# Reordering of the first chunk's key transposes and evacuation, and of the prologue preparation steps, in the main unit loop

A Trainium2 kernel in Tile, reviewed for correctness before it was run.

## The reference

~~~python
import numpy as np
import jax
import jax.numpy as jnp
def _softmax(x, axis=-1):
    return jax.nn.softmax(x, axis=axis)
def _gelu(x):
    return jax.nn.gelu(x, approximate=True)
def _silu(x):
    return jax.nn.silu(x)
def _sigmoid(x):
    return jax.nn.sigmoid(x)
def _layernorm(x, axis=-1, eps=1e-05):
    m = jnp.mean(x, axis=axis, keepdims=True)
    v = jnp.var(x, axis=axis, keepdims=True)
    return (x - m) / jnp.sqrt(v + eps)
def _scatter_add(tgt, idx, src, axis=0):
    return tgt.at[idx].add(src)
def _segment_sum(src, seg, n):
    return jax.ops.segment_sum(src, seg, n)
kernel_name = 'mk_prb_d1_jaxref_r4_4aa810'
def setup_inputs(seed: int=0):
    np.random.seed(seed)
    _w = jnp.asarray
    def _L0_attn_setup():
        import jax, jax.numpy as jnp
        import numpy as np
        B, S, HID = (1, 1024, 512)
        NH, D = (16, 128)
        RATIO, TOPK, WIN = (4, 8, 128)
        ROPE_DIM = D // 2
        EPS = 1e-06
        NEG = -1e+30
        def rmsnorm(x, w):
            return x * jax.lax.rsqrt(jnp.mean(x * x, axis=-1, keepdims=True) + EPS) * w
        def apply_rope(x, pos):
            half = ROPE_DIM // 2
            inv = 1.0 / 10000.0 ** (jnp.arange(half, dtype=x.dtype) * (2.0 / ROPE_DIM))
            ang = pos.astype(x.dtype)[:, None] * inv[None, :]
            cos, sin = (jnp.cos(ang), jnp.sin(ang))
            x1, x2, rest = (x[..., :half], x[..., half:ROPE_DIM], x[..., ROPE_DIM:])
            return jnp.concatenate([x1 * cos - x2 * sin, x1 * sin + x2 * cos, rest], axis=-1)
        key = jax.random.key(seed)
        ks = jax.random.split(key, 16)
        n = jax.random.normal
        s = 0.02
        return {'hidden_states': n(ks[0], (B, S, HID), jnp.float32), 'Wq': n(ks[1], (HID, NH * D)) * s, 'bq': jnp.zeros((NH * D,)), 'Wcmp': n(ks[2], (HID, 1)) * s, 'bcmp': jnp.zeros((1,)), 'Wk': n(ks[3], (HID, D)) * s, 'bk': jnp.zeros((D,)), 'Wv': n(ks[4], (HID, D)) * s, 'bv': jnp.zeros((D,)), 'Wlk': n(ks[5], (HID, NH * D)) * s, 'blk': jnp.zeros((NH * D,)), 'Wlv': n(ks[6], (HID, NH * D)) * s, 'blv': jnp.zeros((NH * D,)), 'qn_w': jnp.ones((D,)), 'kn_w': jnp.ones((D,)), 'Wo': n(ks[7], (NH * D, HID)) * s, 'bo': jnp.zeros((HID,))}
    _L0_attn_in = _L0_attn_setup()
    def _L0_ffn_setup():
        import jax, jax.numpy as jnp
        import numpy as np
        FP8 = jnp.float8_e4m3fn
        key = jax.random.key(seed)
        k1, k2 = jax.random.split(key)
        input1 = jax.random.normal(k1, (2, 1024, 512), dtype=jnp.float32)
        input2 = jax.random.normal(k2, (512, 512), dtype=jnp.float32)
        scale = jnp.array(0.5, dtype=jnp.float32)
        scale1 = jnp.array(0.5, dtype=jnp.float32)
        return {'input1': input1, 'input2': input2, 'scale': scale, 'scale1': scale1}
    _L0_ffn_in = _L0_ffn_setup()
    _d = {'L0_attn_hidden_states': _L0_attn_in['hidden_states'], 'L0_attn_Wq': _L0_attn_in['Wq'], 'L0_attn_bq': _L0_attn_in['bq'], 'L0_attn_Wcmp': _L0_attn_in['Wcmp'], 'L0_attn_bcmp': _L0_attn_in['bcmp'], 'L0_attn_Wk': _L0_attn_in['Wk'], 'L0_attn_bk': _L0_attn_in['bk'], 'L0_attn_Wv': _L0_attn_in['Wv'], 'L0_attn_bv': _L0_attn_in['bv'], 'L0_attn_Wlk': _L0_attn_in['Wlk'], 'L0_attn_blk': _L0_attn_in['blk'], 'L0_attn_Wlv': _L0_attn_in['Wlv'], 'L0_attn_blv': _L0_attn_in['blv'], 'L0_attn_qn_w': _L0_attn_in['qn_w'], 'L0_attn_kn_w': _L0_attn_in['kn_w'], 'L0_attn_Wo': _L0_attn_in['Wo'], 'L0_attn_bo': _L0_attn_in['bo'], 'L0_ffn_input2': _L0_ffn_in['input2'], 'L0_ffn_scale': _L0_ffn_in['scale'], 'L0_ffn_scale1': _L0_ffn_in['scale1']}
    _x0 = _d['L0_attn_hidden_states']
    _d['L0_attn_hidden_states'] = jax.random.normal(jax.random.fold_in(jax.random.key(seed), 1), (4, 1024, 512), dtype=_x0.dtype)
    del _x0
    return _d
def reference(L0_attn_hidden_states, L0_attn_Wq, L0_attn_bq, L0_attn_Wcmp, L0_attn_bcmp, L0_attn_Wk, L0_attn_bk, L0_attn_Wv, L0_attn_bv, L0_attn_Wlk, L0_attn_blk, L0_attn_Wlv, L0_attn_blv, L0_attn_qn_w, L0_attn_kn_w, L0_attn_Wo, L0_attn_bo, L0_ffn_input2, L0_ffn_scale, L0_ffn_scale1):
    def _L0_attn_ref(hidden_states, Wq, bq, Wcmp, bcmp, Wk, bk, Wv, bv, Wlk, blk, Wlv, blv, qn_w, kn_w, Wo, bo):
        import jax, jax.numpy as jnp
        import numpy as np
        B, S, HID = (1, 1024, 512)
        NH, D = (16, 128)
        RATIO, TOPK, WIN = (4, 8, 128)
        ROPE_DIM = D // 2
        EPS = 1e-06
        NEG = -1e+30
        def rmsnorm(x, w):
            return x * jax.lax.rsqrt(jnp.mean(x * x, axis=-1, keepdims=True) + EPS) * w
        def apply_rope(x, pos):
            half = ROPE_DIM // 2
            inv = 1.0 / 10000.0 ** (jnp.arange(half, dtype=x.dtype) * (2.0 / ROPE_DIM))
            ang = pos.astype(x.dtype)[:, None] * inv[None, :]
            cos, sin = (jnp.cos(ang), jnp.sin(ang))
            x1, x2, rest = (x[..., :half], x[..., half:ROPE_DIM], x[..., ROPE_DIM:])
            return jnp.concatenate([x1 * cos - x2 * sin, x1 * sin + x2 * cos, rest], axis=-1)
        Bq, Sq, _ = hidden_states.shape
        C = Sq // RATIO
        scale = 1.0 / jnp.sqrt(jnp.float32(D))
        pos = jnp.arange(Sq)
        q = (hidden_states @ Wq + bq).reshape(Bq, Sq, NH, D).transpose(0, 2, 1, 3)
        q = apply_rope(rmsnorm(q, qn_w), pos)
        w_log = (hidden_states @ Wcmp + bcmp).reshape(Bq, C, RATIO)
        w_cmp = jax.nn.softmax(w_log, axis=-1)
        entries = jnp.einsum('bcr,bcrh->bch', w_cmp, hidden_states.reshape(Bq, C, RATIO, HID))
        block_ends = jnp.arange(1, C + 1) * RATIO - 1
        ck = apply_rope(rmsnorm(entries @ Wk + bk, kn_w), block_ends)
        cv = entries @ Wv + bv
        sc = jnp.einsum('bhsd,bcd->bhsc', q, ck) * scale
        causal = block_ends[None, None, None, :] <= pos[None, None, :, None]
        sc = jnp.where(causal, sc, NEG)
        tv, ti = jax.lax.top_k(sc, TOPK)
        sel = (tv > NEG / 2).astype(sc.dtype)
        m = jnp.max(tv, axis=-1, keepdims=True)
        e = jnp.exp(tv - m) * sel
        pw = e / jnp.maximum(e.sum(axis=-1, keepdims=True), 1e-09)
        v_g = cv[jnp.arange(Bq)[:, None, None, None], ti]
        ctx_sparse = jnp.einsum('bhsk,bhskd->bhsd', pw, v_g)
        lk = apply_rope(rmsnorm((hidden_states @ Wlk + blk).reshape(Bq, Sq, NH, D).transpose(0, 2, 1, 3), kn_w), pos)
        lv = (hidden_states @ Wlv + blv).reshape(Bq, Sq, NH, D).transpose(0, 2, 1, 3)
        nc = Sq // WIN
        qc = q.reshape(Bq, NH, nc, WIN, D)
        def windowize(x):
            prev = jnp.pad(x, ((0, 0), (0, 0), (WIN, 0), (0, 0)))[:, :, :-WIN].reshape(Bq, NH, nc, WIN, D)
            cur = x.reshape(Bq, NH, nc, WIN, D)
            return jnp.concatenate([prev, cur], axis=3)
        kw, vw = (windowize(lk), windowize(lv))
        i = jnp.arange(WIN)[:, None]
        j = jnp.arange(2 * WIN)[None, :]
        rel = i + WIN - j
        band = (rel >= 0) & (rel <= WIN)
        kpos_ok = jnp.arange(nc)[:, None, None] * WIN - WIN + j[None] >= 0
        mask = band[None] & kpos_ok
        sl = jnp.einsum('bhcqd,bhckd->bhcqk', qc, kw) * scale
        sl = jnp.where(mask[None, None], sl, NEG)
        pl = jax.nn.softmax(sl, axis=-1)
        ctx_local = jnp.einsum('bhcqk,bhckd->bhcqd', pl, vw).reshape(Bq, NH, Sq, D)
        merged = (ctx_sparse + ctx_local) * 0.5
        out = merged.transpose(0, 2, 1, 3).reshape(Bq, Sq, NH * D) @ Wo + bo
        return out
    def _L0_ffn_ref(input1, input2, scale, scale1):
        import jax, jax.numpy as jnp
        import numpy as np
        FP8 = jnp.float8_e4m3fn
        q1 = (input1 * scale).astype(FP8)
        q2 = (input2 * scale1).astype(FP8)
        d1 = q1.astype(jnp.float32) * (1.0 / scale)
        d2 = q2.astype(jnp.float32) * (1.0 / scale1)
        return jnp.einsum('bmk,kn->bmn', d1, d2)
    x = L0_attn_hidden_states
    xn = _layernorm(x, axis=-1)
    x = x + _L0_attn_ref(xn, L0_attn_Wq, L0_attn_bq, L0_attn_Wcmp, L0_attn_bcmp, L0_attn_Wk, L0_attn_bk, L0_attn_Wv, L0_attn_bv, L0_attn_Wlk, L0_attn_blk, L0_attn_Wlv, L0_attn_blv, L0_attn_qn_w, L0_attn_kn_w, L0_attn_Wo, L0_attn_bo) + _L0_ffn_ref(xn, L0_ffn_input2, L0_ffn_scale, L0_ffn_scale1)
    return x
_drawn_inputs = setup_inputs
def setup_inputs(seed=0):
    import zlib
    import numpy as np
    out = dict(_drawn_inputs(seed))
    spreads = {'L0_attn_bq': (0.0, 0.8),
     'L0_attn_bk': (0.0, 0.8),
     'L0_attn_bv': (0.0, 0.8),
     'L0_attn_blk': (0.0, 0.8),
     'L0_attn_blv': (0.0, 0.8),
     'L0_attn_qn_w': (1.0, 0.6),
     'L0_attn_kn_w': (1.0, 0.6),
     'L0_attn_bo': (0.0, 0.8)}
    factors = {'L0_attn_Wq': 8.0,
     'L0_attn_Wcmp': 8.0,
     'L0_attn_Wk': 8.0,
     'L0_attn_Wv': 8.0,
     'L0_attn_Wlk': 8.0,
     'L0_attn_Wlv': 8.0,
     'L0_attn_Wo': 8.0}
    for name, (base, spread) in spreads.items():
        noise = np.random.default_rng([zlib.crc32(name.encode()), seed]).standard_normal(out[name].shape)
        drawn = base * np.exp(spread * noise) if base else spread * noise
        out[name] = jnp.asarray(drawn.astype(out[name].dtype))
    for name, factor in factors.items():
        out[name] = (out[name] * factor).astype(out[name].dtype)
    return out
~~~

## The kernel before

This version passed the check below.

~~~python
import math
from contextlib import ExitStack
import numpy as np
import concourse.bass as bass
import concourse.tile as tile
from concourse import mybir
from concourse.bass import ds, ts
from concourse.masks import make_identity
from concourse._compat import with_exitstack
F32 = mybir.dt.float32
BF16 = mybir.dt.bfloat16
U32 = mybir.dt.uint32
AF = mybir.ActivationFunctionType
ALU = mybir.AluOpType
AX = mybir.AxisListType
P = 128
D = 128
RATIO = 4
ROPE = 64
HALF = ROPE // 2
BLK = 32
NB = P // BLK
EPS_LN = 1e-5
EPS_RMS = 1e-6
NEG = -1e30
TAKEN = 3e38
TAKEN_FROM = 1e38
FP8_MIN_NORMAL = 2.0**-6
FP8_OVERFLOW = 1.1 * 2.0**119
@with_exitstack
def kernel_body(
    ctx: ExitStack,
    tc: tile.TileContext,
    hidden: bass.AP,
    Wq: bass.AP,
    bq: bass.AP,
    Wcmp: bass.AP,
    bcmp: bass.AP,
    Wk: bass.AP,
    bk: bass.AP,
    Wv: bass.AP,
    bv: bass.AP,
    Wlk: bass.AP,
    blk: bass.AP,
    Wlv: bass.AP,
    blv: bass.AP,
    qn_w: bass.AP,
    kn_w: bass.AP,
    Wo: bass.AP,
    bo: bass.AP,
    input2: bass.AP,
    scale: bass.AP,
    scale1: bass.AP,
    rope: bass.AP,
    rows: bass.AP,
    out: bass.AP,
):
    nc = tc.nc
    B, S, HID = hidden.shape
    NH = Wq.shape[1] // D
    KK = HID // P
    NCH = S // P
    NU = NH // 2
    NE = P // RATIO
    NT = B * NCH
    NN = NT * NU
    assert S // RATIO <= 2 * P and NU == 8 and HID == 512
    const = ctx.enter_context(tc.tile_pool(name="const", bufs=1))
    work = ctx.enter_context(tc.tile_pool(name="work", bufs=2))
    dram = ctx.enter_context(tc.tile_pool(name="dram", bufs=2, space=bass.MemoryType.DRAM))
    psum = ctx.enter_context(tc.tile_pool(name="psum", bufs=2, space=bass.MemoryType.PSUM))
    def blocks(v):
        return v.rearrange("p (b i) -> p b i", i=BLK)
    def scratch(name, shape=(P, 512), dtype=F32):
        return work.tile(list(shape), dtype, tag="scratch", name=name, bufs=2)
    def pp(name):
        return psum.tile([P, 512], F32, tag="pp", name=name, bufs=2)
    ctx.enter_context(tc.manual_schedule())
    x_tiles, angles = {}, {}
    def load_x(t, purpose):
        b, c = divmod(t, NCH)
        xt = work.tile([P, HID], F32, tag="x", name=f"x_{purpose}_{t}")
        nc.sync.dma_start(xt, hidden[b, ts(c, P), :])
        x_tiles[purpose, t] = xt
    def load_angles(t):
        c = t % NCH
        cs = work.tile([P, ROPE], F32, tag="cs", name=f"cs_{t}")
        nc.sync.dma_start(cs, rope[ts(c, P), :])
        cse = work.tile([NE, ROPE], F32, tag="cse", name=f"cse_{t}")
        nc.sync.dma_start(
            cse, rope.rearrange("(n r) f -> n r f", r=RATIO)[ts(c, NE), RATIO - 1, :]
        )
        angles[t] = (cs, cse)
    wqk_sb = [const.tile([P, KK, 512], F32, name=f"wqk_{u}") for u in range(NU)]
    wlv_sb = [const.tile([P, KK, 256], F32, name=f"wlv_{u}") for u in range(NU)]
    wo_sb = [const.tile([P, 2, HID], F32, name=f"wo_{u}") for u in range(NU)]
    def load_wqk(u, engine):
        for i, w in enumerate((Wq, Wlk)):
            engine.dma_start(
                wqk_sb[u][:, :, ts(i, 256)], w[:, ts(u, 256)].rearrange("(k p) n -> p k n", p=P)
            )
    def load_wlv(u, engine):
        engine.dma_start(wlv_sb[u], Wlv[:, ts(u, 256)].rearrange("(k p) n -> p k n", p=P))
    def load_wo(u, engine):
        engine.dma_start(wo_sb[u], Wo[ts(u, 256), :].rearrange("(h p) n -> p h n", p=P))
    wkv_sb = const.tile([P, KK, 2 * D + 1], F32, name="wkv_sb")
    bias_f = work.tile([P, 1024], F32, tag="probT", name="bias_f", bufs=1)[0:BLK, 0:512]
    bkv_sb = const.tile([NE, 2 * D], F32, name="bkv_sb")
    norm_w = const.tile([P, 2, D], F32, name="norm_w")
    bcmp_sb = const.tile([P, 1], F32, name="bcmp_sb")
    scales = const.tile([P, 2], F32, name="scales")
    blv_n = work.tile([P, 2, P], F32, tag="cT", name="blv_n", bufs=1)[0:NH, 0, :]
    load_x(0, "norm")
    nc.vector.memset(bias_f, 0.0)
    nc.scalar.dma_start(bias_f[0:NU, 0:256], bq.rearrange("(u n) -> u n", u=NU))
    nc.scalar.dma_start(bias_f[0:NU, 256:512], blk.rearrange("(u n) -> u n", u=NU))
    load_wqk(0, nc.sync)
    with nc.allow_non_contiguous_dma(reason="512 words once"):
        nc.scalar.dma_start(
            wkv_sb[:, :, 2 * D : 2 * D + 1], Wcmp.rearrange("(k p) o -> p k o", p=P)
        )
    nc.sync.dma_start(wkv_sb[:, :, 0:D], Wk.rearrange("(k p) n -> p k n", p=P))
    nc.sync.dma_start(wkv_sb[:, :, D : 2 * D], Wv.rearrange("(k p) n -> p k n", p=P))
    nc.scalar.dma_start(norm_w[:, 0, :], qn_w.partition_broadcast(P))
    nc.scalar.dma_start(norm_w[:, 1, :], kn_w.partition_broadcast(P))
    nc.scalar.dma_start(bcmp_sb, bcmp.partition_broadcast(P))
    load_wqk(1, nc.sync)
    load_angles(0)
    nc.scalar.dma_start(bkv_sb[:, 0:D], bk.partition_broadcast(NE))
    nc.scalar.dma_start(bkv_sb[:, D : 2 * D], bv.partition_broadcast(NE))
    load_x(1, "norm")
    load_wqk(2, nc.sync)
    load_wlv(0, nc.sync)
    load_wlv(1, nc.sync)
    load_wlv(2, nc.sync)
    load_angles(1)
    def late_loads():
        nc.scalar.dma_start(blv_n, blv.rearrange("(h d) -> h d", h=NH))
        nc.scalar.dma_start(scales[:, 0:1], scale.partition_broadcast(P))
        nc.scalar.dma_start(scales[:, 1:2], scale1.partition_broadcast(P))
    bias_b = const.tile([P, 512], BF16, name="bias_b")
    nc.vector.memset(bias_b, 0.0)
    nhalf = const.tile([P, 4], F32, name="nhalf")
    nc.vector.memset(nhalf, -0.5)
    logits = const.tile([P, BLK], F32, name="logits")
    nc.vector.memset(logits, 0.0)
    picks = const.tile([P, NE], F32, name="picks")
    ident = const.tile([P, P], F32, name="ident")
    make_identity(nc, ident)
    inv = const.tile([P, 1], F32, name="inv")
    sel = const.tile([P, NU], BF16, name="sel")
    mask_b = const.tile([P, 2 * P + NE], BF16, name="mask_b")
    bo_sb = const.tile([P, HID], F32, name="bo_sb")
    blvT = const.tile([P, NH], F32, name="blvT")
    def small_constants():
        nc.vector.tensor_scalar(
            norm_w[:, 0, :], norm_w[:, 0, :], 1.0 / math.sqrt(D), None, ALU.mult
        )
        part = work.tile([P, 1024], F32, tag="probB", name="part", bufs=1).bitcast(BF16)
        part = part[0:BLK, 0:512]
        nc.vector.tensor_copy(bias_b[0:BLK, :], bias_f)
        nc.vector.tensor_tensor(bias_f, bias_f, bias_b[0:BLK, :], ALU.subtract)
        nc.vector.tensor_copy(part, bias_f)
        nc.vector.tensor_copy(bias_b[BLK : 2 * BLK, :], part)
        nc.vector.tensor_tensor(bias_f, bias_f, part, ALU.subtract)
        nc.vector.tensor_copy(bias_b[2 * BLK : 3 * BLK, :], bias_f)
        nc.vector.tensor_tensor(
            sel, ident[:, 0:NU], ident[:, BLK : BLK + NU], ALU.add
        )
        nc.vector.tensor_tensor(
            sel, sel, ident[:, 2 * BLK : 2 * BLK + NU], ALU.add
        )
    def pick_tokens():
        nc.gpsimd.memset(picks, 1.0)
        for base, step, mult in ((0, -RATIO, 1), (RATIO - 1, RATIO, -1)):
            nc.gpsimd.affine_select(
                out=picks,
                in_=picks,
                compare_op=ALU.is_ge,
                fill=0.0,
                base=base,
                pattern=[[step, NE]],
                channel_multiplier=mult,
            )
    def masks():
        mask_f = scratch("mask_f")
        nc.gpsimd.memset(mask_f[:, 0 : 2 * P + NE], 0.0)
        for cols, step, base, mult in (
            (ds(0, P), 1, 0, -1),
            (ds(P, P), -1, 0, 1),
            (ds(2 * P, NE), -RATIO, 1 - RATIO, 1),
        ):
            n = NE if step == -RATIO else P
            nc.gpsimd.affine_select(
                out=mask_f[:, cols],
                in_=mask_f[:, cols],
                compare_op=ALU.is_ge,
                fill=NEG,
                base=base,
                pattern=[[step, n]],
                channel_multiplier=mult,
            )
        nc.vector.tensor_copy(mask_b, mask_f[:, 0 : 2 * P + NE])
    def late_constants():
        nc.scalar.dma_start(bo_sb, bo.partition_broadcast(P))
        nc.vector.tensor_tensor(inv, scales[:, 0:1], scales[:, 1:2], ALU.mult)
        nc.vector.reciprocal(inv, inv)
        bp = pp("blvT_ps")
        nc.tensor.transpose(bp[:, 0:NH], blv_n, ident[:NH, :NH])
        nc.scalar.activation(blvT, bp[:, 0:NH], AF.Copy, scale=0.5)
    first_row = {}
    def load_first_row(u):
        row = work.tile([P, 1024], F32, tag="probB", name=f"first_row_{u}", bufs=1)[:, 0:512]
        for i, w in enumerate((Wq, Wlk)):
            nc.sync.dma_start(row[:, ts(i, 256)], w[0, ts(u, 256)].partition_broadcast(P))
        first_row[u] = row
    def fold_first_row(u):
        w = wqk_sb[u]
        nc.vector.tensor_tensor(
            w, w, first_row.pop(u).unsqueeze(1).to_broadcast([P, KK, 512]), ALU.subtract
        )
        for i, bias in enumerate((bq, blk)):
            nc.sync.dma_start(
                w[0:1, 0, ts(i, 256)], bias[ts(u, 256)].partition_broadcast(1)
            )
    def quantize(dst, src, scalar, tag, m=None):
        v = scratch(f"qv_{tag}") if tag[0] == "x" else src
        if m is None:
            m = scratch(f"qm_{tag}")
        nc.vector.tensor_scalar(v, src, scalar, None, ALU.mult)
        nc.vector.tensor_scalar(
            m.bitcast(U32), v.bitcast(U32), 0x7F800000, None, ALU.bitwise_and
        )
        nc.vector.tensor_scalar(m, m, FP8_MIN_NORMAL, 1.5 * 2.0**20, ALU.max, ALU.mult)
        nc.gpsimd.tensor_tensor(v, v, m, ALU.add)
        yield
        nc.gpsimd.tensor_tensor(v, v, m, ALU.subtract)
        yield
        nc.gpsimd.tensor_scalar(m, v, FP8_OVERFLOW, 0.0, ALU.mult, ALU.mult)
        yield
        nc.gpsimd.tensor_tensor(dst, v, m, ALU.add)
        yield
    w2_sb = const.tile([P, KK, HID], BF16, name="w2_sb")
    w2_raw = [wo_sb[NU // 2 + k][:, 0, :] for k in range(KK)]
    def round_w2():
        for k in range(KK):
            spare = wo_sb[NU // 2 + k][:, 1, :]
            yield from quantize(w2_sb[:, k, :], w2_raw[k], scales[:, 1:2], f"w2_{k}", spare)
    def rstd_of(ss, n, mul, eps, name):
        r = work.tile([P, 4], F32, tag="rstd", name=name, bufs=4)
        r = r[: ss.shape[0], 0:n]
        nc.gpsimd.tensor_scalar(r, ss, mul, eps, ALU.mult, ALU.add)
        nc.gpsimd.tensor_tensor(r, r, nhalf[: ss.shape[0], 0:n], ALU.pow)
        return r
    def square_sum(acc, src, name):
        junk = work.tile([P, D], BF16, tag="junk", name=f"junk_{name}", bufs=1)
        nc.scalar.activation(junk[: src.shape[0]], src, AF.Square, accum_out=acc)
    def rotate(th, cs, nh, a, name):
        p = th.shape[0]
        a = a.rearrange("p (h t f) -> p h t f", h=nh, t=2)
        bb = work.tile([p, nh, 2, HALF], F32, tag=f"ropeb{nh}", name=f"rb_{name}", bufs=1)
        x12 = th[:, :, 0:ROPE].rearrange("p h (t f) -> p h t f", t=2)
        def wide(v):
            return v.unsqueeze(1).unsqueeze(1).to_broadcast([p, nh, 2, HALF])
        nc.gpsimd.tensor_tensor(bb, x12, wide(cs[:, HALF:ROPE]), ALU.mult)
        yield
        nc.vector.tensor_tensor(a, x12, wide(cs[:, 0:HALF]), ALU.mult)
        yield
        nc.vector.tensor_tensor(x12[:, :, 0, :], a[:, :, 0, :], bb[:, :, 1, :], ALU.subtract)
        nc.vector.tensor_tensor(x12[:, :, 1, :], a[:, :, 1, :], bb[:, :, 0, :], ALU.add)
    entries = {}
    chunks = {}
    def chunk_prep(t):
        b, c = divmod(t, NCH)
        xt = x_tiles.pop(("norm", t))
        if c == 0:
            entries[b] = (
                work.tile([P, 2 * P], F32, tag="ckT", name=f"ckT_{b}"),
                work.tile([P, 2, D], F32, tag="cv", name=f"cv_{b}"),
            )
        ckT, cv = entries[b]
        st = work.tile([P, 8], F32, tag="lnst", name=f"lnst_{t}")
        nc.vector.bn_stats(st[:, 0:6], xt)
        nc.vector.bn_aggr(st[:, 6:8], st[:, 0:6])
        r = rstd_of(st[:, 7:8], 1, 1.0, EPS_LN, f"lnr_{t}")
        yield "A0"
        if c == 0:
            nc.gpsimd.memset(cv, 0.0)
        yield "B0"
        xn = None
        if t:
            off = work.tile([P, 2], F32, tag="off", name=f"off_{t}")
            nc.gpsimd.tensor_scalar(off[:, 0:1], st[:, 6:7], -1.0, None, ALU.mult)
            nc.scalar.activation(
                xt, xt, AF.Identity, bias=off[:, 0:1], scale=1.0, accum_out=off[:, 1:2]
            )
            nc.gpsimd.tensor_scalar(off[:, 1:2], off[:, 1:2], 1.0 / HID, None, ALU.mult)
        else:
            xn = scratch(f"xn_{t}")
            nc.vector.tensor_scalar(xn, xt, st[:, 6:7], r, ALU.subtract, ALU.mult)
        yield "A1"
        if t:
            xn = scratch(f"xn_{t}")
            nc.vector.tensor_scalar(xn, xt, off[:, 1:2], r, ALU.subtract, ALU.mult)
        yield "B1"
        xp = pp(f"xp_{t}")
        for k in range(KK):
            nc.tensor.transpose(xp[:, ts(k, P)], xn[:, ts(k, P)], ident)
        yield "A2"
        xnT = work.tile([P, KK + 1, P], F32, tag="xnT", name=f"xnT_{t}")
        nc.scalar.copy(xnT[:, 0:KK, :].rearrange("p k s -> p (k s)"), xp)
        if t:
            nc.scalar.copy(xnT[:, KK, :], xp[:, 0:P])
            nc.vector.memset(xnT[0:1, KK, :], 1.0)
        chunks[t] = xnT
        yield "B2"
        yp = pp(f"yp_{t}")
        for k in range(KK):
            nc.tensor.matmul(
                yp[:, 0 : 2 * D + 1],
                xnT[:, k, :],
                wkv_sb[:, k, :],
                start=(k == 0),
                stop=(k == KK - 1),
            )
        yield "A3"
        y = scratch(f"y_{t}")[:, 0 : 2 * D + 1]
        nc.scalar.copy(y[:, 0 : 2 * D], yp[:, 0 : 2 * D])
        nc.gpsimd.memset(y[:, 2 * D : 2 * D + 1], 1.0)
        nc.vector.tensor_scalar(
            logits[:, 0:1], yp[:, 2 * D : 2 * D + 1], bcmp_sb, None, ALU.add
        )
        row = work.tile([P, 2, BLK], F32, tag="row", name=f"row_{t}", bufs=1)
        red = work.tile([P, BLK // RATIO], F32, tag="red", name=f"red_{t}", bufs=1)
        nc.vector.transpose(row[:, 0, :], logits)
        fours = row[:, 0, :].rearrange("p (n r) -> p n r", r=RATIO)
        nc.vector.tensor_reduce(red, fours, AX.X, ALU.max)
        nc.vector.tensor_tensor(
            fours, fours, red.unsqueeze(2).to_broadcast([P, BLK // RATIO, RATIO]), ALU.subtract
        )
        nc.scalar.activation(row[:, 0, :], row[:, 0, :], AF.Exp)
        yield "B3"
        yield "A4"
        spread_w = work.tile([P, NE], F32, tag="spread", name=f"spread_{t}", bufs=1)
        nc.vector.transpose(row[:, 1, :], row[:, 0, :])
        nc.vector.tensor_scalar(spread_w, picks, row[:, 1, 0:1], None, ALU.mult)
        yield "B4"
        ep = pp(f"ep_{t}")
        nc.tensor.matmul(ep[0:NE, 0 : 2 * D + 1], spread_w, y, start=True, stop=True)
        yield "A5"
        total = work.tile([NE, 1], F32, tag="total", name=f"total_{t}", bufs=1)
        kv = work.tile([NE, 2, D], F32, tag="kv", name=f"kv_{t}", bufs=1)
        nc.vector.reciprocal(total, ep[0:NE, 2 * D : 2 * D + 1])
        nc.vector.scalar_tensor_tensor(
            kv.rearrange("p h d -> p (h d)"),
            ep[0:NE, 0 : 2 * D],
            total,
            bkv_sb,
            ALU.mult,
            ALU.add,
        )
        yield "B5"
        g, o = divmod(c * NE, P)
        nc.scalar.copy(cv[o : o + NE, g, :], kv[:, 1, :])
        ess = work.tile([NE, 1], F32, tag="ess", name=f"ess_{t}", bufs=1)
        square_sum(ess, kv[:, 0, :], f"e{t}")
        er = rstd_of(ess, 1, 1.0 / D, EPS_RMS, f"er_{t}")
        yield "A6"
        yield "B6"
        ck = kv[:, 0:1, :]
        nc.vector.scalar_tensor_tensor(
            ck[:, 0, :], ck[:, 0, :], er, norm_w[0:NE, 1, :], ALU.mult, ALU.mult
        )
        ra = work.tile([NE, ROPE], F32, tag="ra_e", name=f"ra_e{t}", bufs=1)
        rotation = rotate(ck, angles[t][1], 1, ra, f"e{t}")
        next(rotation)
        next(rotation)
        yield "A7"
        for _ in rotation:
            pass
        yield "B7"
        cp = pp(f"cp_{t}")
        nc.tensor.transpose(cp[:, 0:NE], ck[:, 0, :], ident[:NE, :NE])
        yield "A8"
        nc.scalar.copy(ckT[:, ts(c, NE)], cp[:, 0:NE])
        yield "B8"
    def chunk_eight(t):
        yield
        xt, xnT = x_tiles["sum", t], chunks[t]
        x8 = work.tile([P, KK * P], BF16, tag="x8", name=f"x8_{t}", bufs=1)
        src = xnT[:, 0:KK, :].rearrange("p k s -> p (k s)")
        yield from quantize(x8, src, scales[:, 0:1], f"x_{t}")
        yield
        fp = pp(f"fp_{t}")
        for k in range(KK):
            nc.tensor.matmul(
                fp, x8[:, ts(k, P)], w2_sb[:, k, :], start=(k == 0), stop=(k == KK - 1)
            )
        yield
        f = scratch(f"f_{t}")
        nc.vector.scalar_tensor_tensor(f, fp, inv, bo_sb, ALU.mult, ALU.add)
        nc.gpsimd.tensor_tensor(xt, xt, f, ALU.add)
    units = {}
    def place(n):
        return divmod(n, NU)
    def queries(n):
        t, u = place(n)
        xnT = chunks[t]
        qp = psum.tile([P, 512], F32, tag="qp", name=f"qp_{n}")
        for k in range(KK):
            nc.tensor.matmul(
                qp,
                xnT[:, k if k or not t else KK, :],
                wqk_sb[u][:, k, :],
                start=(k == 0),
                stop=(t > 0 and k == KK - 1),
            )
        if not t:
            nc.tensor.matmul(
                qp, sel[:, u : u + 1].to_broadcast([P, P]), bias_b, start=False, stop=True
            )
        ss = work.tile([P, 4], F32, tag="ss", name=f"ss_{n}")
        units[n] = {"qp": qp, "ss": ss}
    def squares(n, heads):
        w = units[n]
        for i in heads:
            square_sum(w["ss"][:, i : i + 1], w["qp"][:, ts(i, D)], f"{n}_{i}")
    def spread(n):
        w = units[n]
        w["r"] = rstd_of(w["ss"], 4, 1.0 / D, EPS_RMS, f"r_{n}")
    def normalize(n, heads):
        w = units[n]
        qp, r = w["qp"], w["r"]
        if "th" not in w:
            w["th"] = work.tile([P, 4, D], F32, tag="th", name=f"th_{n}", bufs=1)
        th = w["th"]
        for i in heads:
            nc.vector.scalar_tensor_tensor(
                th[:, i, :],
                qp[:, ts(i, D)],
                r[:, i : i + 1],
                norm_w[:, i // 2, :],
                ALU.mult,
                ALU.mult,
            )
    def rotation_of(n):
        w = units[n]
        th = w["th"]
        w.pop("qp")
        thb = work.tile([P, NB, 2, 2 * BLK], F32, tag="thb", name=f"thb_{n}", bufs=1)
        spare = thb.rearrange("p b t x -> p (b t x)")[:, 0 : 4 * ROPE]
        w["rotation"] = rotate(th, angles[place(n)[0]][0], 4, spare, f"{n}")
        next(w["rotation"])
        w["thb"] = thb
    def go_on_rotating(n):
        next(units[n]["rotation"])
    def end_rotation(n):
        for _ in units[n].pop("rotation"):
            pass
    def by_dma(n):
        return NU <= n < NN - 1
    def turn_keys_here(n):
        w = units[n]
        th = w.pop("th")
        w.pop("thb")
        w["tq"] = tq = pp(f"tq_{n}")
        for i in range(4):
            nc.tensor.transpose(tq[:, ts(i, P)], th[:, i, :], ident)
    def keep_keys(n):
        w = units[n]
        tq = w.pop("tq").rearrange("p (t g a i) -> p t g a i", t=2, g=2, a=NB)
        qT, lkT = key_tiles(n)
        nc.scalar.copy(qT.rearrange("p a (i g) -> p g a i", g=2), tq[:, 0])
        nc.scalar.copy(lkT.rearrange("p a (g i) -> p g a i", g=2), tq[:, 1])
    def key_tiles(n):
        w = units[n]
        qT = work.tile([P, NB, 2 * BLK], F32, tag="qT", name=f"qT_{n}", bufs=3)
        lkT = work.tile([P, NB, 2 * BLK], F32, tag="lkT", name=f"lkT_{n}", bufs=NU + 3)
        w["qT"], w["lkT"] = qT.rearrange("p a (i g) -> p (a i) g", g=2), lkT
        return qT, lkT
    def turn_keys(n):
        w = units[n]
        th = w.pop("th").rearrange("p g (b i) -> p b g i", i=BLK)
        thb = w.pop("thb")
        nc.vector.transpose(
            thb[:, :, 0, :].rearrange("p b (i g) -> p b g i", g=2), th[:, :, 0:2, :]
        )
        nc.vector.transpose(
            thb[:, :, 1, :].rearrange("p b (g i) -> p b g i", g=2), th[:, :, 2:4, :]
        )
        turned = dram.tile([NB, NB, BLK, 4 * BLK], F32, tag="qk", name=f"qk_{n}")
        for a in range(NB):
            nc.sync.dma_start(
                turned[a].rearrange("b j x -> j b x"),
                thb[ds(a * BLK, BLK)].rearrange("p b t x -> p b (t x)"),
            )
        w["turned"] = turned
    def fetch_keys(n):
        w = units[n]
        turned = w.pop("turned").rearrange("a b j (t x) -> t (b j) a x", t=2)
        for tile_, of in zip(key_tiles(n), (0, 1)):
            nc.sync.dma_start(tile_, turned[of])
    def values_of(n):
        t, u = place(n)
        xnT = chunks[t]
        vp = pp(f"vp_{n}")
        for k in range(KK):
            nc.tensor.matmul(
                vp[:, 0:256],
                xnT[:, k, :],
                wlv_sb[u][:, k, :],
                start=(k == 0),
                stop=(k == KK - 1),
            )
        units[n]["vp"] = vp
    def keep_values(n):
        w = units[n]
        lv = work.tile([P, 2, D], F32, tag="lv", name=f"lv_{n}", bufs=NU + 2)
        nc.scalar.copy(lv.rearrange("p h d -> p (h d)"), w.pop("vp")[:, 0:256])
        w["lv"] = lv
    probs = [work.tile([P, 512], F32, name=f"prob_{h}", bufs=1) for h in range(2)]
    def columns(n):
        t, _ = place(n)
        c = t % NCH
        lo = 0 if c else P
        m = (c + 1) * NE
        return c, m, ds(lo, 2 * P - lo), ds(2 * P, m)
    def scores(n, h):
        t, _ = place(n)
        c, m, loc, spa = columns(n)
        w = units[n]
        qT, lkT = w["qT"], w["lkT"]
        ckT, _ = entries[t // NCH]
        if not h:
            w["sc"] = psum.tile([P, 2, 512], F32, tag="sc", name=f"sc_{n}", bufs=1)
        sc = w["sc"][:, h, :]
        q = qT[:, :, h]
        if c:
            nc.tensor.matmul(
                blocks(sc[:, 0:P]),
                q,
                units[n - NU]["lkT"][:, :, ds(h * BLK, BLK)],
                start=True,
                stop=True,
            )
        nc.tensor.matmul(
            blocks(sc[:, P : 2 * P]), q, lkT[:, :, ds(h * BLK, BLK)], start=True, stop=True
        )
        nc.tensor.matmul(sc[:, spa], q, ckT[:, 0:m], start=True, stop=True)
    def weigh(n):
        c, m, loc, spa = columns(n)
        w = units[n]
        sc = w.pop("sc")
        top = work.tile([P, 2, 8], F32, tag="top", name=f"top_{n}")
        neg = [
            [
                work.tile([P, 1], F32, tag=f"neg_{h}_{part}", name=f"neg_{h}_{part}_{n}")
                for part in range(2)
            ]
            for h in range(2)
        ]
        tot = work.tile([P, 2, 2], F32, tag="tot", name=f"tot_{n}")
        taken = work.tile([P, 2, 2 * P], BF16, tag="taken", name=f"taken_{n}", bufs=1)
        if n % (NU * NCH) == 0:
            for prob in probs:
                nc.gpsimd.memset(prob[:, 2 * P + NE : 4 * P], 0.0)
        for h in range(2):
            nc.vector.tensor_tensor_reduce(
                sc[:, h, loc],
                sc[:, h, loc],
                mask_b[:, loc],
                -1.0,
                TAKEN,
                ALU.add,
                ALU.min,
                neg[h][0],
            )
        last = sc[:, :, ds(2 * P + m - NE, NE)]
        nc.vector.tensor_tensor(
            last,
            last,
            mask_b[:, 2 * P : 2 * P + NE].unsqueeze(1).to_broadcast([P, 2, NE]),
            ALU.add,
        )
        for h in range(2):
            nc.vector.max(top[:, h, :], sc[:, h, spa])
            nc.vector.tensor_scalar(
                neg[h][1], top[:, h, 0:1], -1.0, 1e29, ALU.mult, ALU.min
            )
            nc.vector.match_replace(taken[:, h, 0:m], top[:, h, :], sc[:, h, spa], TAKEN)
        for h in range(2):
            nc.scalar.activation(
                probs[h][:, loc],
                sc[:, h, loc],
                AF.Exp,
                bias=neg[h][0],
                scale=-1.0,
                accum_out=tot[:, h, 0:1],
            )
            nc.scalar.activation(probs[h][:, spa], sc[:, h, spa], AF.Exp, bias=neg[h][1])
        w.update(tot=tot, taken=taken)
    def settle(n):
        c, m, loc, spa = columns(n)
        w = units[n]
        tot, taken = w["tot"], w.pop("taken")
        for h in range(2):
            nc.vector.scalar_tensor_tensor(
                probs[h][:, spa],
                taken[:, h, 0:m],
                TAKEN_FROM,
                probs[h][:, spa],
                ALU.is_ge,
                ALU.mult,
                accum_out=tot[:, h, 1:2],
            )
        nc.vector.tensor_scalar(tot, tot, 1e-9, None, ALU.max)
        nc.vector.reciprocal(tot, tot)
        for h in range(2):
            nc.vector.tensor_scalar(
                probs[h][:, spa], probs[h][:, spa], tot[:, h, 1:2], None, ALU.mult
            )
    def settle_window(n):
        _, _, loc, _ = columns(n)
        tot = units[n].pop("tot")
        for h in range(2):
            nc.scalar.mul(probs[h][:, loc], probs[h][:, loc], tot[:, h, 0:1])
    def parts_of(n):
        c, m, _, _ = columns(n)
        return range(0 if c else 1, 3 if m <= P else 4)
    def of_heads(tile_, n):
        g = 2 * len(parts_of(n))
        return tile_[:, 0 : NB * g * BLK].rearrange("p (b g i) -> p b g i", g=g, i=BLK)
    def turn(n):
        parts = parts_of(n)
        g = len(parts)
        pb = work.tile([P, 1024], F32, tag="probB", name=f"probB_{n}", bufs=1)
        pb = of_heads(pb, n)
        for h in range(2):
            prob = probs[h]
            nc.vector.transpose(
                pb[:, :, ds(h * g, g), :],
                prob[:, parts[0] * P : (parts[-1] + 1) * P].rearrange(
                    "p (g b i) -> p b g i", b=NB, i=BLK
                ),
            )
        turned = dram.tile([P, 1024], F32, tag="pr", name=f"pr_{n}")
        turned = turned[:, 0 : NB * 2 * g * BLK]
        nc.sync.dma_start(turned, pb.rearrange("p b g i -> p (b g i)"))
        units[n]["pr"] = turned
    def turn_here(n):
        w, parts = units[n], parts_of(n)
        g = len(parts)
        w["tp"] = []
        for h in range(2):
            prob = probs[h]
            if h and g == 2:
                tp = tp[:, g * P :]
            else:
                tp = pp(f"tp_{n}_{h}")
            for i in range(g):
                nc.tensor.transpose(tp[:, ts(i, P)], prob[:, ts(parts[i], P)], ident)
            w["tp"].append(tp[:, 0 : g * P])
    def keep_turned(n):
        w, g = units[n], len(parts_of(n))
        probT = work.tile([P, 1024], F32, tag="probT", name=f"probT_{n}", bufs=1)
        probT = of_heads(probT, n)
        for h, tp in enumerate(w.pop("tp")):
            nc.scalar.copy(
                probT[:, :, ds(h * g, g), :],
                tp.rearrange("p (g a i) -> p a g i", a=NB, i=BLK),
            )
        w["probT"] = probT
    def fetch(n):
        probT = work.tile([P, 1024], F32, tag="probT", name=f"probT_{n}", bufs=1)
        probT = of_heads(probT, n)
        turned = units[n].pop("pr").rearrange("(a j) (b x) -> b j a x", a=NB, b=NB)
        for b in range(NB):
            nc.sync.dma_start(
                probT[ds(b * BLK, BLK)].rearrange("j a g i -> j a (g i)"), turned[b]
            )
        units[n]["probT"] = probT
    def values(n):
        t, _ = place(n)
        _, cv = entries[t // NCH]
        w, parts = units[n], parts_of(n)
        cp = psum.tile([P, 2, P], F32, tag="ctx", name=f"cp_{n}", bufs=1)
        probT = w.pop("probT")
        for h in range(2):
            for i in parts:
                if i < 2:
                    v = (w if i else units[n - NU])["lv"][:, h, :]
                else:
                    v = cv[:, i - 2, :]
                nc.tensor.matmul(
                    blocks(cp[:, h, :]),
                    v,
                    probT[:, :, h * len(parts) + i - parts[0], :],
                    start=(i == parts[0]),
                    stop=(i == parts[-1]),
                )
        w["cp"] = cp
    def keep_context(n):
        _, u = place(n)
        w = units[n]
        cT = work.tile([P, 2, P], F32, tag="cT", name=f"cT_{n}", bufs=1)
        cp = w.pop("cp")
        for h in range(2):
            nc.scalar.activation(
                cT[:, h, :],
                cp[:, h, :],
                AF.Identity,
                bias=blvT[:, 2 * u + h : 2 * u + h + 1],
                scale=0.5,
            )
        w["cT"] = cT
    outs = {}
    def to_output(n):
        t, u = place(n)
        b, c = divmod(t, NCH)
        if u == 0:
            outs[t] = psum.tile([P, HID], F32, tag="out", name=f"op_{t}", bufs=1)
        op, cT = outs[t], units[n].pop("cT")
        for h in range(2):
            nc.tensor.matmul(
                op,
                cT[:, h, :],
                wo_sb[u][:, h, :],
                start=(u == 0 and h == 0),
                stop=(u == NU - 1 and h == 1),
            )
        if u == NU - 1:
            xt = x_tiles.pop(("sum", t))
            nc.vector.tensor_tensor(xt, xt, op, ALU.add)
            nc.sync.dma_start(out[b, ts(c, P), :], xt)
    running = []
    def steps(n=1):
        for g in running:
            for _ in range(n):
                next(g, None)
    def until(g, step):
        for at in g:
            if at == step:
                break
    def for_unit(n, *todo):
        if 0 <= n < NN:
            for f, *more in todo:
                f(n, *more)
    warm = pp("warm")
    for _ in range(12):
        nc.tensor.matmul(warm, bias_b[:, 0:P], bias_b, start=True, stop=True)
    first, rounding = chunk_prep(0), round_w2()
    until(first, "A1")
    until(first, "B2")
    small_constants()
    pick_tokens()
    masks()
    for s in range(-3, NN + 2):
        t, u = place(s)
        if s == -2 or u == 7 and 0 <= t and t + 2 < NT:
            running = [*running[-2:], chunk_prep(t + 2)]
        if u == 3 and 0 <= t < NT:
            load_x(t, "sum")
        if u == 5 and 0 <= t < NT:
            running = [*running[-2:], chunk_eight(t)]
        if u == 4 and 0 <= t and t + 2 < NT:
            load_x(t + 2, "norm")
        for_unit(s, (scores, 0), (scores, 1))
        for_unit(s - 2, (keep_context,))
        for_unit(s, (weigh,))
        if 0 <= s < NU - 1:
            for_unit(s + 1, (turn_keys_here,))
        for_unit(s + 3, (queries,))
        if s < 0:
            for_unit(s + 1, (turn_keys_here,))
            until(first, ("B3", "B6", "B7")[s + 3])
        for_unit(s + 2, (normalize, (0, 1, 2)))
        for_unit(s, (settle,))
        for_unit(s + 2, (normalize, (3,)), (rotation_of,))
        for_unit(s, (settle_window,))
        for_unit(s + 2, (go_on_rotating,))
        if by_dma(s):
            turn(s)
        steps()
        for_unit(s + 3, (squares, (0, 1, 2, 3)), (spread,))
        if s + 1 < NU:
            for_unit(s + 1, (keep_keys,))
        for_unit(s - 2, (to_output,))
        steps()
        for_unit(s + 2, (end_rotation,))
        if s + 2 >= NU:
            for_unit(s + 2, (turn_keys,))
        for_unit(s + 1, (values_of,))
        if s == -1:
            until(first, "B8")
        if not by_dma(s):
            for_unit(s, (turn_here,))
        for_unit(s - 1, (values,))
        if by_dma(s):
            fetch(s)
        else:
            for_unit(s, (keep_turned,))
        if s + 2 >= NU:
            for_unit(s + 2, (fetch_keys,))
        for_unit(s + 1, (keep_values,))
        if 0 <= s < NU:
            fold_first_row(s)
        if 0 <= s + 1 < NU:
            load_first_row(s + 1)
        if s < NU:
            if s == -2:
                late_loads()
            if s == -1:
                late_constants()
                for k in range(KK):
                    nc.scalar.dma_start(w2_raw[k], input2[ts(k, P), :])
            if 0 <= s < KK:
                for _ in range(4):
                    next(rounding, None)
            if 3 <= s + 6 < NU:
                load_wqk(s + 6, nc.scalar)
            if 3 <= s + 4 < NU:
                load_wlv(s + 4, nc.scalar)
            if 0 <= s + 1 < NU:
                load_wo(s + 1, nc.scalar)
        if u == 6 and 0 <= t and t + 2 < NT:
            load_angles(t + 2)
        units.pop(s - 1 - NU, None)
_INS = [
    "L0_attn_hidden_states", "L0_attn_Wq", "L0_attn_bq", "L0_attn_Wcmp", "L0_attn_bcmp",
    "L0_attn_Wk", "L0_attn_bk", "L0_attn_Wv", "L0_attn_bv", "L0_attn_Wlk", "L0_attn_blk",
    "L0_attn_Wlv", "L0_attn_blv", "L0_attn_qn_w", "L0_attn_kn_w", "L0_attn_Wo", "L0_attn_bo",
    "L0_ffn_input2", "L0_ffn_scale", "L0_ffn_scale1",
]
_OUTS = [((4, 1024, 512), "float32")]
def _constants(seq):
    freq = np.float32(1.0) / np.float32(10000.0) ** (
        np.arange(HALF, dtype=np.float32) * np.float32(2.0 / ROPE)
    )
    ang = np.arange(seq, dtype=np.float32)[:, None] * freq[None, :]
    rope = np.concatenate([np.cos(ang), np.sin(ang)], axis=1).astype(np.float32)
    r = np.arange(P) % 32
    rows = [(r // 3 == s) for s in range(3)] + [(r % 3 == k) for k in range(3)]
    return {"rope": rope, "rows": np.stack(rows, axis=1).astype(np.float32)}
def kernel(**inputs):
    import concourse.bacc as _bacc
    from concourse.bass_utils import run_bass_kernel_spmd as _run
    nc = _bacc.Bacc("TRN2", target_bir_lowering=False, num_devices=1)
    given = {name: np.ascontiguousarray(inputs[name]).reshape(np.shape(inputs[name]) or (1,)) for name in _INS}
    given.update(_constants(given[_INS[0]].shape[1]))
    arrays, args = {}, []
    for name, a in given.items():
        arrays[f"in_{name}_dram"] = a
        args.append(
            nc.dram_tensor(
                f"in_{name}_dram", a.shape, mybir.dt.from_np(a.dtype), kind="ExternalInput"
            ).ap()
        )
    for i, (shape, dtype) in enumerate(_OUTS):
        dt = mybir.dt.from_np(np.dtype(dtype))
        args.append(nc.dram_tensor(f"out_{i}_dram", shape, dt, kind="ExternalOutput").ap())
    with tile.TileContext(nc) as tc:
        kernel_body(tc, *args)
    r = _run(nc, [arrays], core_ids=[0])
    return r.results[0]["out_0_dram"]
~~~

## The change

For the units of the first chunk, the keys and queries are transposed on TensorE. The change puts that transpose and its ScalarE evacuation side by side, ahead of the softmax work of the current unit, so that `qT` and `lkT` of the next unit are ready sooner and their PSUM tile is freed at once. The three prologue trips now share one path with the later trips, and chunk 0's preparation is driven forward in a single call per trip, with its last transpose issued earlier.

~~~diff
--- before.py
+++ after.py
@@ -765,15 +765,14 @@
         if u == 4 and 0 <= t and t + 2 < NT:
             load_x(t + 2, "norm")
         for_unit(s, (scores, 0), (scores, 1))
         for_unit(s - 2, (keep_context,))
+        if s < NU - 1:
+            for_unit(s + 1, (turn_keys_here,), (keep_keys,))
         for_unit(s, (weigh,))
-        if 0 <= s < NU - 1:
-            for_unit(s + 1, (turn_keys_here,))
         for_unit(s + 3, (queries,))
         if s < 0:
-            for_unit(s + 1, (turn_keys_here,))
-            until(first, ("B3", "B6", "B7")[s + 3])
+            until(first, ("B3", "B6", "A8")[s + 3])
         for_unit(s + 2, (normalize, (0, 1, 2)))
         for_unit(s, (settle,))
         for_unit(s + 2, (normalize, (3,)), (rotation_of,))
         for_unit(s, (settle_window,))
@@ -781,18 +780,14 @@
         if by_dma(s):
             turn(s)
         steps()
         for_unit(s + 3, (squares, (0, 1, 2, 3)), (spread,))
-        if s + 1 < NU:
-            for_unit(s + 1, (keep_keys,))
         for_unit(s - 2, (to_output,))
         steps()
         for_unit(s + 2, (end_rotation,))
         if s + 2 >= NU:
             for_unit(s + 2, (turn_keys,))
         for_unit(s + 1, (values_of,))
-        if s == -1:
-            until(first, "B8")
         if not by_dma(s):
             for_unit(s, (turn_here,))
         for_unit(s - 1, (values,))
         if by_dma(s):
~~~

## The check

The check is the build for the chip, then a run in the instruction-level simulator with its race detector on. The run must end, and the outputs must be finite and agree with the reference within bounds. The ways it can end:

A. it passes
B. a data race: two accesses to the same memory (SBUF, PSUM or DRAM) that nothing orders, a PSUM bank conflict among them
C. a semaphore race: a wait that different increments can meet, or an increment or clear that is not ordered with a wait and can change what the wait sees
D. deadlock or hang: instructions wait on each other for ever, whether the build finds the cycle, the simulator stops, or the run times out
E. NaN or inf turns up in an output or on the way
F. wrong values: finite, but they differ from the reference by more than the check allows
G. a read of memory that was never written or still holds another tile's data, or an access out of bounds
H. the build refuses the kernel: no space, an operand or instruction that the hardware rules do not allow, or a check of the builder such as low-precision accumulation
I. the chip stops the program with an error

## The review, before the run

**PSUM tag `pp` (2 slots).** `turn_keys_here(s+1)` writes `tq`, and `keep_keys(s+1)` now drains it at once. Before, `tq` stayed live across the first `steps()`, where a chunk step may also take a slot. At most two tiles are live now:
- A chunk tile taken in the first `steps()` is copied out in the second.
- Then come `vp` plus one `tp`, because chunk 0 has `g == 2` and both heads share a tile.
- At `s = NN-1` there are two `tp` tiles and no `vp`.

No slot deadlock follows. The banks add up to pp 2, qp 2, sc 2, ctx 1 and out 1, which is 8.

**`th`, `thb` (1 slot each).** Unit `s+1` is normalized and its rotation ended on trip `s-1`. `turn_keys_here(s+1)` reads `th` before `normalize(s+2)` writes the next one. For unit 0 this is trip -1, after trip -2 ran `end_rotation(0)`. Safe.

**`qT` (3), `lkT` (NU+3 = 11).** At trip `s` the writes come after `scores(s)` has been issued. `qT` holds at most units s, s+1 and s+2. `lkT` needs about ten. At `s = 6`, `keep_keys(7)` precedes `fetch_keys(8)`, so tag order is kept. `scores(s+1)` reads one trip later. Safe.

**Engine order.** ScalarE now takes the key copies before `weigh(s)`'s exponentials. They wait on PE transposes whose inputs were finished a trip earlier. `sc` is released by `weigh`, and no key step depends on it. There is no cycle. Tile derives cross-engine waits from tile accesses, and each moved call still stands after its producers and before its readers, so moving the calls removes no ordering here.

**Chunk 0's preparation (least trust).** `first` is advanced only by `until(first, ...)`. It is never put in `running`: at `s == -2` the list receives `chunk_prep(1)`, and later trips add `chunk_prep(t + 2)` or `chunk_eight(t)`. The targets are now `("B3", "B6", "A8")`, and the old `if s == -1: until(first, "B8")` is gone. The end of the generator reads:

- `nc.tensor.transpose(cp[:, 0:NE], ck[:, 0, :], ident[:NE, :NE])`
- `yield "A8"`
- `nc.scalar.copy(ckT[:, ts(c, NE)], cp[:, 0:NE])`
- `yield "B8"`

`until` breaks as soon as "A8" is yielded, so the generator is suspended before the copy. No later line resumes it. The transpose into `cp_0` is issued, but its result never reaches `ckT_0[:, 0:32]`.

The reader is `scores(0, 0)` at `s = 0`: `nc.tensor.matmul(sc[:, spa], q, ckT[:, 0:m], ...)`. With `c = 0`, `m = (c + 1) * NE = 32`, exactly the columns left out.

Nothing else fills them. There is no memset of `ckT`; `cv` gets one. `chunk_prep(1)` writes columns 32:64. It makes two steps per trip from `s = -2`, so its copy, on the eighteenth step, is issued at `s = 6`. When `scores(0)` runs, no byte of `ckT_0` has been written. All later chunks of batch 0 also read columns 0:32.

The simulator therefore meets a TensorE read of never-written SBUF. If that read were let through, NaN would enter `sc`, then `top` and the probabilities. The builder might also object first to a tile that is read before it has a slot.

**Rest of chunk 0.** `cv[0:32, 0, :]` is copied before "A6", which trip -1's run to "A8" passes. `logits`, `row` and `kv` are complete. `chunks[0]` is set before "B2", in time for `queries(0)`. Other chunks are drained by `steps()` through "B8".

**Numerics and shapes.** The moved calls use unchanged views and dtypes.

Chances: A 2%, B 1%, C 1%, D 4%, E 14%, F 2%, G 70%, H 5%, I 1%.
Forecast: G

## The result

The version read memory that it had not written, or went out of bounds.

~~~text
RuntimeError: Attempt to read data for sbuf tensor ckT_0_164 (id: 56) accessed memory that's uninitialized
~~~

## The repair

A later version passed the same check. Against the failing version:

~~~diff
--- before.py
+++ after.py
@@ -771,7 +771,7 @@
         for_unit(s, (weigh,))
         for_unit(s + 3, (queries,))
         if s < 0:
-            until(first, ("B3", "B6", "A8")[s + 3])
+            until(first, ("B3", "B6", "B8")[s + 3])
         for_unit(s + 2, (normalize, (0, 1, 2)))
         for_unit(s, (settle,))
         for_unit(s + 2, (normalize, (3,)), (rotation_of,))
~~~

## Why

**The fault.** Chunk 0's preparation is the generator `first = chunk_prep(0)`. Only calls of `until(first, ...)` advance it. It is never put in `running`: that list receives `chunk_prep(t + 2)`, which is `chunk_prep(1)` on trip -2, and later the `chunk_eight` generators.

The version that passed had two calls that mattered near the end. On trip -1 it ran `until(first, ("B3", "B6", "B7")[s + 3])`. Later in the same trip it ran `if s == -1: until(first, "B8")`. The change deleted the second call and moved the last target from "B7" to "A8".

`until` leaves its loop as soon as the yielded label equals the target. The code after that label then waits for a further `next`. The end of `chunk_prep` runs in this order:

- `nc.tensor.transpose(cp[:, 0:NE], ck[:, 0, :], ident[:NE, :NE])`
- `yield "A8"`
- `nc.scalar.copy(ckT[:, ts(c, NE)], cp[:, 0:NE])`
- `yield "B8"`

With "A8" as the last target, the transpose is issued and the copy never is. No later line resumes `first`.

**How the message comes about.** `scores` is the only reader of `ckT`. Its first call is `scores(0, 0)` on trip 0, which issues `nc.tensor.matmul(sc[:, spa], q, ckT[:, 0:m], start=True, stop=True)`. There `c = 0`, so `m = (c + 1) * NE = 32`. The matmul reads columns 0 to 31 of `ckT_0`, exactly the columns that the missing copy should have written.

No other instruction covers them. In `chunk_prep` `cv` gets a memset, `ckT` none. `chunk_prep(1)` writes columns 32 to 63. It yields 18 times, its copy runs on the 18th `next`, and it gets two per trip from trip -2, so that copy is issued on trip 6.

The tag `ckT` has two slots by the pool's `bufs=2`, and `ckT_0` is the first tile of its tag. The simulator finds bytes that were never written and reports `accessed memory that's uninitialized` for `ckT_0_164`.

**The repair.** Its single changed line makes the last target "B8". On trip -1 the generator now runs the transpose, passes "A8", issues the copy and stops at "B8". That is ahead of `scores(0, 0)` in code order, so the copy becomes the write that the matmul's read depends on. The data is really produced, so this cures the fault and does not merely silence the check.

The lines of the change that move the key transposes and their copies have nothing to do with the failure. The call `for_unit(s + 1, (turn_keys_here,), (keep_keys,))` stands in its new place ahead of `weigh` in the repaired version too, and that version passed.

**What is not settled.** The message names the tensor and neither the instruction nor the columns. That the read was the matmul of `scores(0, 0)` is read from the code. Putting the removed `until(first, "B8")` back on trip -1 should serve equally well (not run).

## On a chip

Yes, it would do harm on a chip: the missing copy is a missing computation, so the matmuls of batch 0 would take whatever bytes lay in columns 0 to 31 of `ckT_0` as the first 32 compressed keys, and the sparse scores and top-8 choices would be wrong. This rests on the code alone; nothing shown says what SBUF would hold there, so whether the result would be finite is open.

## The review in hindsight

The review was right and put most of its weight on G. The deciding step was to ask who advances `first`, and then to read `until` against the yields: "the generator is suspended before the copy. No later line resumes it." Matching `m = 32` with the missing columns, and ruling out both a memset and `chunk_prep(1)` as other writers, turned that into a forecast of an uninitialised read of `ckT_0`.

There is one small slip. The review says the copy into `cv` comes before "A6", "which trip -1's run to "A8" passes". Trip -2 already runs to "B6", which lies after "A6", so that copy is issued a trip earlier. The conclusion that `cv` is ready stands. Its guess that the builder might object first did not come true.

## What to carry to other kernels

When a kernel drives generators by label, the work after the target label has not been issued. If such a target is changed or a final draining call is removed, list the instructions between the new target and the generator's end, and find which line, if any, still runs them. For each of those that writes a tile, compare the columns it writes with the first read of that tile. Where a later step reads an SBUF tile that is filled from PSUM, issuing the PSUM write is not enough: check that the copy out to SBUF is issued too.
